# A change to a kernel

A Trainium2 kernel in raw Bass for eight cores. Each change is traced through the code before it is run; then its result is given, and at the end why.

## The inputs

From the reference program:

~~~python
kernel_name = 'mk_seq_preln_d1_jaxref_1024_b41d9e'
def setup_inputs(seed: int = 0):
    np.random.seed(seed)
    _w = jnp.asarray
    def _L0_attn_setup():
        import jax, jax.numpy as jnp
        import numpy as np
        BLOCK = 1024
        def _block_cumsum_flat(x):
            shape = x.shape
            flat = x.reshape(-1, BLOCK)
            y = jnp.cumsum(flat, axis=-1)
            return y.reshape(shape)
        key = jax.random.key(seed)
        k1, k2, k3 = jax.random.split(key, 3)
        b, s, h = (8, 4096, 1024)
        x = jax.random.normal(k1, (b, s, h), dtype=jnp.float32)
        bound = 1.0 / np.sqrt(h)
        W = jax.random.uniform(k2, (h, h), dtype=jnp.float32, minval=-bound, maxval=bound)
        bias = jax.random.uniform(k3, (h,), dtype=jnp.float32, minval=-bound, maxval=bound)
        return {'x': x, 'W': W, 'bias': bias}
    _L0_attn_in = _L0_attn_setup()
    def _L0_ffn_setup():
        import jax, jax.numpy as jnp
        import numpy as np
        D_IN, D_HID = (1024, 4096)
        def _ternary(key, shape):
            return jax.random.randint(key, shape, -1, 2).astype(jnp.float32)
        def _tlin(x, w, s):
            return jnp.einsum('bsi,oi->bso', x, w) * s
        key = jax.random.key(seed)
        ks = jax.random.split(key, 12)
        inv = lambda fan: 1.0 / np.sqrt(fan).astype(np.float32)
        return {'x': jax.random.normal(ks[0], (4, 2048, D_IN), dtype=jnp.float32), 'w1_w': _ternary(ks[1], (D_HID, D_IN)), 'w1_s': jax.random.uniform(ks[2], (D_HID,), dtype=jnp.float32) * inv(D_IN), 'w2_w': _ternary(ks[3], (D_HID, D_IN)), 'w2_s': jax.random.uniform(ks[4], (D_HID,), dtype=jnp.float32) * inv(D_IN), 'h1_w': _ternary(ks[5], (D_HID, D_HID)), 'h1_s': jax.random.uniform(ks[6], (D_HID,), dtype=jnp.float32) * inv(D_HID), 'h2_w': _ternary(ks[7], (D_HID, D_HID)), 'h2_s': jax.random.uniform(ks[8], (D_HID,), dtype=jnp.float32) * inv(D_HID), 'w3_w': _ternary(ks[9], (D_IN, D_HID)), 'w3_s': jax.random.uniform(ks[10], (D_IN,), dtype=jnp.float32) * inv(D_HID)}
    _L0_ffn_in = _L0_ffn_setup()
    _d = {
        "L0_attn_x": _L0_attn_in["x"],
        "L0_attn_W": _L0_attn_in["W"],
        "L0_attn_bias": _L0_attn_in["bias"],
        "L0_ffn_w1_w": _L0_ffn_in["w1_w"],
        "L0_ffn_w1_s": _L0_ffn_in["w1_s"],
        "L0_ffn_w2_w": _L0_ffn_in["w2_w"],
        "L0_ffn_w2_s": _L0_ffn_in["w2_s"],
        "L0_ffn_h1_w": _L0_ffn_in["h1_w"],
        "L0_ffn_h1_s": _L0_ffn_in["h1_s"],
        "L0_ffn_h2_w": _L0_ffn_in["h2_w"],
        "L0_ffn_h2_s": _L0_ffn_in["h2_s"],
        "L0_ffn_w3_w": _L0_ffn_in["w3_w"],
        "L0_ffn_w3_s": _L0_ffn_in["w3_s"],
    }
    _x0 = _d["L0_attn_x"]
    _d["L0_attn_x"] = jax.random.normal(jax.random.fold_in(jax.random.key(seed), 1), (8, 2048, 1024), dtype=_x0.dtype)
    del _x0
    return _d
~~~

## The kernel

This version passes the check below. Parts that the changes do not touch are left out, as marked.

~~~python
import numpy as np
import ml_dtypes
import concourse.bass as bass
import concourse.mybir as mybir
from contextlib import ExitStack
from concourse.bass_utils import run_bass_kernel_spmd
BF16NP = ml_dtypes.bfloat16
F32 = mybir.dt.float32
BF16 = mybir.dt.bfloat16
AF = mybir.ActivationFunctionType
ALU = mybir.AluOpType
ADD, SUB, MUL = ALU.add, ALU.subtract, ALU.mult
P = 128
C = 1024
HT = 512
NCH = 2
TPC = NCH * C
ND = 8
INV_D = 1.0 / 1024.0
EPS = 1e-5
ORDER = (1, 6, 5, 2, 7, 3, 4)
OPENS = {1: 1, 2: 1, 6: 6, 7: 6, 4: 6, 5: 5, 3: 5}
ORDER_FIRST = (1, 3, 2, 6, 5, 7, 4)
OPENS_FIRST = {1: 1, 2: 1, 6: 6, 7: 6, 4: 6, 5: 3, 3: 3}
SECOND_BANK = (5, 4)
NU = 52
NQ = 44
def first(n):
    return n % NU in (16, 32, 48)
def order_of(n):
    return ORDER_FIRST if first(n) else ORDER
def opener(n, p):
    return (OPENS_FIRST if first(n) else OPENS)[p]
def layer_of(i):
    return "w12" if i < 16 else "h1" if i < 32 else "h2" if i < 48 else "w3"
def group_of(n):
    c, i = divmod(n, NU)
    return NQ * c + (i // 2 if i < 16 else i - 8)
def last_unit(q):
    c, g = divmod(q, NQ)
    return NU * c + (2 * g + 1 if g < 8 else g + 8)
def doubled(n):
    c, i = divmod(n, NU)
    return (NU + 16) * c + (2 * (i + 1) if i < 16 else 16 + i + 1)
def pairs_upto(n):
    c, i = divmod(n, NU)
    return 16 * c + min(i + 1, 16)
def hidden_upto(n):
    c, i = divmod(n, NU)
    return 32 * c + max(0, min(i + 1, 48) - 16)
def outs_upto(n):
    c, i = divmod(n, NU)
    return 4 * c + max(0, i + 1 - 48)
def plain_upto(n):
    return n + 1 - outs_upto(n)
PLACES = {}
# ... lines 57 to 65 left out
NORM_PARTS = {3: (0, 1), 4: (1, 3), 5: (3, 4), 6: (4, 6), 8: (6, 8)}
SPILL_PARTS = ((0, 8), (8, 15))
H23_PARTS = {3: (8, 15, 16), 2: (8, 16), 1: (16,)}
T_NO = {}
# ... lines 70 to 76 left out
NEXT = {"w12": "h1", "h1": "h2", "h2": "w3"}
RHS = {1: "B11", 2: "B21", 3: "B22", 4: "T4", 5: "T1", 6: "T2", 7: "T3"}
def tensor_order():
    def norm(k, c):
        return [("LN", k, c, 0), ("LN", k, c, 1)]
    out = [("BIAS",), ("LN", 1, 0, 0)] + [("HH", 0, m) for m in range(4)] + [("LN", 1, 0, 1)]
    out += [("HH", 1, m) for m in range(3)] + norm(1, 1) + [("HH", 1, 3), ("H", 1, 0), ("H", 1, 1)] + norm(2, 0)
    out += [("H", 1, o) for o in range(2, 8)]
    for n in range(NCH * NU):
        out += [("P", n, p) for p in order_of(n)]
        if n == 1:
            out += norm(2, 1)
    return out
PE_AT = {k: i + 1 for i, k in enumerate(tensor_order())}
CHAINS = [k for k in tensor_order() if k[0] != "P" or opener(k[1], k[2]) == k[2]]
CHAIN_AT = {k: i for i, k in enumerate(CHAINS)}
def build_nc():
    nc = bass.Bass("TRN2", target_bir_lowering=False)
    def din(name, shape, dt=F32):
        return nc.dram_tensor(name, shape, dt, kind="ExternalInput").ap()
# ... lines 97 to 109 left out
    outT = nc.dram_tensor("outT", [1024, TPC], F32, kind="ExternalOutput").ap()
    x1d = nc.dram_tensor("x1d", [1024, TPC], F32, kind="Internal").ap()
    xnd = nc.dram_tensor("xnd", [P, 8192], BF16, kind="Internal").ap()
    sp12 = nc.dram_tensor("sp12", [P, 8192], BF16, kind="Internal").ap()
    sp22 = nc.dram_tensor("sp22", [P, 8192], BF16, kind="Internal").ap()
    with ExitStack() as stack:
        ec = stack.enter_context
        def sb(name, n, dt):
            return ec(nc.sbuf_tensor(name, [P, n], dt))
        def sem(name):
            return ec(nc.semaphore(name))
        sl = [sb("sl%d" % i, 8192, BF16) for i in range(9)]
        raw = [sb("raw%d" % i, 8192, BF16) for i in range(2)]
        sums = sb("sums", 3 * 2048, BF16)
        tmp = sb("tmp", 4096, F32)
        x_more = sb("x_more", HT, F32)
        ones_sb = sb("ones_sb", P, BF16)
        s1_sb = sb("s1_sb", 32, F32)
        s2_sb = sb("s2_sb", 32, F32)
        sh1_sb = sb("sh1_sb", 32, F32)
        sh2_sb = sb("sh2_sb", 32, F32)
        s3_sb = sb("s3_sb", 8, F32)
        bias_sb = sb("bias_sb", 8, F32)
        cst = sb("cst", 3, F32)
        ps = [ec(nc.psum_tensor("ps%d" % i, [P, C], F32)) for i in range(4)]
        s_const, s_brow = sem("s_const"), sem("s_brow")
        s_wl = [sem("s_wl%d" % i) for i in range(ND)]
        s_x0l = [[sem("s_x0l%d_%d" % (h, i)) for i in range(ND)] for h in range(2)]
        s_x1l = [sem("s_x1l%d" % i) for i in range(ND)]
        s_x1 = [sem("s_x1_%d" % c) for c in range(NCH)]
        s_xnst, s_xnld = sem("s_xnst"), sem("s_xnld")
        s_w = [[sem("s_w%d_%d" % (i, b)) for b in range(4)] for i in range(2)]
        s_st12 = [sem("s_st12_%d" % i) for i in range(2)]
        s_st22 = [sem("s_st22_%d" % i) for i in range(2)]
        s_b12 = [sem("s_b12_%d" % i) for i in range(2)]
        s_b22 = [sem("s_b22_%d" % i) for i in range(2)]
        s_rx = [[sem("s_rx%d_%d" % (t, i)) for i in range(4)] for t in range(2)]
        s_out = [sem("s_out%d" % i) for i in range(4)]
        s_pe = sem("s_pe")
        v_set, v_bsum, v_wcum, v_bias = sem("v_set"), sem("v_bsum"), sem("v_wcum"), sem("v_bias")
        v_xbf, v_var, v_xc, v_xn = sem("v_xbf"), sem("v_var"), sem("v_xc"), sem("v_xn")
        v_t, v_xh, v_x1 = sem("v_t"), sem("v_xh"), sem("v_x1")
        v_S = {k: sem("v_S%d" % k) for k in (1, 2, 3, 4)}
        v_T = {k: sem("v_T%d" % k) for k in (1, 2, 3, 4)}
        v_X = {k: sem("v_X%d" % k) for k in (1, 2, 3, 4)}
        v_uD = sem("v_uD")
        v_u2, v_q, v_c22, v_c12, v_c21 = sem("v_u2"), sem("v_q"), sem("v_c22"), sem("v_c12"), sem("v_c21")
        v_r12, v_r21, v_r22 = sem("v_r12"), sem("v_r21"), sem("v_r22")
        e_c11 = sem("e_c11")
        a_xbf, a_sq, a_cast, a_mbf, a_msq = sem("a_xbf"), sem("a_sq"), sem("a_cast"), sem("a_mbf"), sem("a_msq")
        a_ln, a_exp = sem("a_ln"), sem("a_exp")
        a_s1, a_s1s, a_g0, a_s22 = sem("a_s1"), sem("a_s1s"), sem("a_g0"), sem("a_s22")
        a_c22, a_c12, a_c21 = sem("a_c22"), sem("a_c12"), sem("a_c21")
        g_xc, g_u0, g_u1 = sem("g_xc"), sem("g_u0"), sem("g_u1")
        block = ec(nc.Block())
        def f32(t, lo, n):
            return t[:, lo // 2: lo // 2 + 2 * n].bitcast(F32)
        def x_t(c, i):
            return f32(sl[2 * c + i // 4], 4096 * (i % 4), C)
        def w_raw(i):
            return f32(sl[4 + i // 4], 4096 * (i % 4), C)
        def w_cum(i):
            return sl[6][:, i * C:(i + 1) * C]
        def xbf(c, i):
            return sl[7 + c][:, i * C:(i + 1) * C]
        def xb2(c, i):
            return sl[4 + c][:, i * C:(i + 1) * C]
        def sq(k, c, i):
            t = {(1, 0): raw[1], (1, 1): raw[0], (2, 0): raw[1], (2, 1): sl[0]}[k, c]
            return t[:, i * C:(i + 1) * C]
        def half(ap, h):
            return ap[:, h * HT:(h + 1) * HT]
        def msq(k, c, h):
            return f32(sl[8], 8192 + 2048 * h, HT) if (k, c) == (2, 1) else tmp[:, 2048 + 512 * h: 2560 + 512 * h]
        def var(k, c, h):
            if (k, c) == (2, 1):
                return f32(sl[8], 12288 + 2048 * h, HT)
            lo = C * (k == 1 and c == 1) + HT * h
            return tmp[:, lo:lo + HT]
        def root1(c):
            return tmp[:, C * c: C * c + C]
# ... lines 191 to 195 left out
        def blk(q, b):
            return raw[q % 2][:, b * 2048:(b + 1) * 2048]
        def ssum(k):
            return sums[:, {1: 0, 2: 1, 4: 2}[k] * 2048: {1: 0, 2: 1, 4: 2}[k] * 2048 + 2048]
        def lhs(q, p):
            if p in (1, 2, 4, 7):
                return blk(q, {1: 0, 2: 1, 7: 2, 4: 3}[p])
            return ssum({5: 1, 6: 2, 3: 4}[p])
        def x_blk(c, i, h, k0=0, k1=4):
            t = sl[PLACES[c, "h1"]["X"]]
            return t[:, (4 * i + k0) * C: (4 * i + k1) * C].rearrange("p (k t) -> p k t", t=C)[:, :, h * HT:(h + 1) * HT]
        def x_sum(c, k):
            t = sl[PLACES[c, "h1"]["XT"]]
            j = {2: 0, 3: 1, 4: 2}[k]
            return t[:, j * 2048:(j + 1) * 2048]
        def x_sum3(c, k):
            return x_sum(c, k).rearrange("p (k t) -> p k t", t=HT)
        def rhs_first(c, p, k):
            if p in (1, 2, 3, 5):
                i, h = {1: (0, 0), 2: (1, 0), 3: (1, 1), 5: (0, 1)}[p]
                return sl[PLACES[c, "h1"]["X"]][:, (4 * i + k) * C + h * HT: (4 * i + k) * C + (h + 1) * HT]
            return x_sum(c, {6: 2, 7: 3, 4: 4}[p])[:, k * HT:(k + 1) * HT]
        def opnd(c, layer, name, k0, k1=None):
            t = sl[PLACES[c, layer][name]]
            return t[:, k0 * HT:(k0 + 1 if k1 is None else k1) * HT]
        def big(c, j):
            return f32(sl[PLACES[c, "h1"]["T4"]], 4096 * j, C)
        def gate0_f(c):
            return big(c, 1)
        def s1_big(c):
            return big(c, 0)
        def u2_big(c):
            return big(c, 2)
        def q_big(c):
            return big(c, 3)
# ... lines 231 to 233 left out
        def stage12(k):
            return tmp[:, 256 * (k % 2): 256 * (k % 2) + 256].bitcast(BF16)
        def stage22(k):
            return tmp[:, 512 + 256 * (k % 2): 512 + 256 * (k % 2) + 256].bitcast(BF16)
        q_h, s1_h, u2_h = tmp[:, 1024:1536], tmp[:, 3072:3584], tmp[:, 3584:4096]
        def x_blocks(c, j):
            if j % 2 == 0:
                return [tmp[:, 512 * b: 512 * b + 512] for b in range(4)]
            t = sl[PLACES[c, "w3"]["free"][1]]
            return [x_more[:, :], tmp[:, 2560:3072], f32(t, 12288, HT), f32(t, 14336, HT)]
        s1_o, u2_o, q_o = tmp[:, 2048:2560], tmp[:, 3072:3584], tmp[:, 3584:4096]
        def bank(key):
            return ps[CHAIN_AT[key] % 4]
        def bank_of(n, p):
            return bank(("P", n, opener(n, p)))
        def one_bank(n, p):
            return half(bank_of(n, p), 1 if first(n) and p in SECOND_BANK else 0)
        def read_out(key):
            if key[0] == "BIAS":
# ... lines 253 to 267 left out
        def xbf_done(c, h, i):
            return (v_xbf, 8 + i + 1) if c else (a_xbf, i + 1) if h else (v_xbf, i + 1)
        def sq_no(k, c, h, i):
            return 8 * h + i + 1 if (k, c) == (1, 0) else 8 + 8 * (2 * (k - 1) + c) + i + 1
        def xc_no(k, c, i):
            return 8 * (2 * (k - 1) + c) + i + 1
        def ln_no(k, c, h):
            return 2 * {(1, 0): 0, (1, 1): 1, (2, 0): 2, (2, 1): 3}[k, c] + h + 1
        @block.sync
        def _(e):
            e.dma_start(out=brow, in_=biasr).then_inc(s_brow, 16)
            def load_half(h):
                for i in range(ND):
                    e.dma_start(out=half(x_t(0, i), h), in_=xT[i * P:(i + 1) * P, h * HT:(h + 1) * HT]
                                ).then_inc(s_x0l[h][i], 16)
# ... lines 283 to 288 left out
            for c in range(NCH):
                for i in range(ND):
                    e.wait_ge(v_x1, ND * c + i + 1)
                    e.dma_start(out=x1d[i * P:(i + 1) * P, c * C:(c + 1) * C], in_=x_t(c, i)).then_inc(s_x1[c], 16)
            e.wait_ge(v_xn, 16)
            e.dma_start(out=xnd, in_=sl[5][:, :]).then_inc(s_xnst, 16)
            def spill(n, k):
# ... lines 296 to 311 left out
                for t in range(2):
                    e.wait_ge(s_st22[t], 16 * ((done + 1 - t) // 2))
                e.wait_ge(s_pe, PE_AT["P", n, 6])
                for t, (k0, k1) in enumerate(SPILL_PARTS):
                    e.dma_start(out=opnd(c, nxt, "B22", k0, k1), in_=sp22[:, k0 * HT:k1 * HT]).then_inc(s_b22[t], 16)
            k = 0
            for c in range(NCH):
                for i in range(16, 48):
                    n = NU * c + i
                    spill(n, k)
                    k += i % 16 < 15
                    if i == 31:
                        for t in range(2):
                            e.wait_ge(s_b12[t], 16 * (2 * c + 1))
                            e.wait_ge(s_b22[t], 16 * (2 * c + 1))
                    if i == 47 and c == 0:
                        for t in range(2):
                            e.wait_ge(s_b12[t], 32)
                            e.wait_ge(s_b22[t], 32)
                def load_residual(j):
                    for b, (t, oh, h) in enumerate(zip(x_blocks(c, j), (0, 0, 1, 1), (0, 1, 0, 1))):
                        o = 4 * oh + j
                        e.dma_start(out=t, in_=x1d[o * P:(o + 1) * P, c * C + h * HT: c * C + (h + 1) * HT]
                                    ).then_inc(s_rx[j % 2][b], 16)
                for j in range(4):
                    n = NU * c + 48 + j
                    if j == 0:
                        e.wait_ge(a_c22, hidden_upto(n))
                        for c2 in range(c + 1):
                            e.wait_ge(s_x1[c2], 128)
                        for t2 in range(2):
                            e.wait_ge(s_st12[t2], 16 * 15 * (c + 1))
                            e.wait_ge(s_st22[t2], 16 * 15 * (c + 1))
                        load_residual(0)
                        e.wait_ge(s_pe, PE_AT["P", n - 1, 4])
                        load_residual(1)
                    elif j < 3:
                        for b in range(4):
                            e.wait_ge(s_out[b], 16 * (4 * c + j))
                        load_residual(j + 1)
                        if c == 0 and j == 1:
                            e.wait_ge(s_xnst, 16)
                            e.dma_start(out=sl[PLACES[1, "h1"]["X"]][:, :], in_=xnd).then_inc(s_xnld, 16)
                    x11, x12, x21, x22 = x_blocks(c, j)
                    for b, t, oh, h, ready, cnt in ((0, x11, 0, 0, e_c11, doubled(n)), (3, x22, 1, 1, v_c22, n + 1),
                                                    (1, x12, 0, 1, v_c12, n + 1), (2, x21, 1, 0, v_c21, n + 1)):
                        o = 4 * oh + j
                        e.wait_ge(ready, cnt)
                        e.dma_start(out=outT[o * P:(o + 1) * P, c * C + h * HT: c * C + (h + 1) * HT], in_=t
                                    ).then_inc(s_out[b], 16)
            for b in range(4):
                e.wait_ge(s_out[b], 16 * 8)
        @block.gpsimd
        def _(e):
            def load(q, b):
                c, g = divmod(q, NQ)
                src, r = (w12, g) if g < 8 else (h1w, g - 8) if g < 24 else (h2w, g - 24) if g < 40 else (w3w, g - 40)
                r = 4 * r + b
                e.dma_start(out=blk(q, b), in_=src[r * P:(r + 1) * P, :]).then_inc(s_w[q % 2][b], 16)
            def refill(q):
                if q + 2 >= NCH * NQ:
                    return
                n = last_unit(q)
                e.wait_ge(s_pe, PE_AT["P", n, 7])
                load(q + 2, 2)
                load(q + 2, 0)
                e.wait_ge(s_pe, PE_AT["P", n, 3])
                load(q + 2, 1)
                e.wait_ge(s_pe, PE_AT["P", n, 4])
                load(q + 2, 3)
            for i in range(ND):
                e.wait_ge(a_mbf, ln_no(1, 0, 0))
                e.tensor_tensor(half(xbf(0, i), 0), half(xbf(0, i), 0), half(mbf, 0), SUB).then_inc(g_xc, 1)
            e.wait_ge(s_pe, PE_AT["LN", 1, 1, 1])
            for b in (2, 3, 0, 1):
                load(0, b)
            e.wait_ge(s_pe, PE_AT["LN", 2, 0, 1])
            for b in (2, 3, 0, 1):
                load(1, b)
            for c in range(NCH):
                for p in range(16):
                    n = NU * c + p
                    if n == 0:
                        e.wait_ge(s_x1[0], 128)
                        e.wait_ge(s_x1[1], 128)
                    q = NQ * c + p // 2
                    if p % 2 == 1:
                        e.wait_ge(s_pe, PE_AT["P", n, 7])
                        load(q + 2, 2)
                        load(q + 2, 0)
                        e.wait_ge(s_pe, PE_AT["P", n, 3])
                        load(q + 2, 1)
                    e.wait_ge(v_c22, n + 1)
                    e.wait_ge(a_c12, hidden_upto(n) + 2 * pairs_upto(n))
                    for h, name in enumerate(("B12", "B22")):
                        e.tensor_tensor(opnd(c, "h1", name, p), half(gate1, h), half(c22_big, h), MUL).then_inc(g_u1, 1)
                    if p % 2 == 1:
                        e.wait_ge(s_pe, PE_AT["P", n, 4])
                        load(q + 2, 3)
                    e.wait_ge(v_c21, n + 1)
                    for h, name in enumerate(("B11", "B21")):
                        e.tensor_tensor(opnd(c, "h1", name, p), half(gate0, h), half(c21_big, h), MUL).then_inc(g_u0, 1)
                for i in range(16, NU):
                    refill(group_of(NU * c + i))
        @block.tensor
        def _(e):
            def wait_banks(key):
                if CHAIN_AT[key] >= 4:
                    e.wait_ge(*read_out(CHAINS[CHAIN_AT[key] - 4]))
            def bias_columns():
                e.wait_ge(v_bsum, 1)
                for t in range(ND):
                    m = e.matmul(bank(("BIAS",))[:, t:t + 1], bsum[:, t * P:(t + 1) * P], cst[0:1, 2:3], start=True, stop=True)
                m.then_inc(s_pe, 1)
# ... lines 426 to 440 left out
            def attn_tile(h, o, i):
                return e.matmul(half(bank(("HH", h, o // 2)), o % 2), w_cum(i)[:, o * P:(o + 1) * P], half(xbf(0, i), h),
                                start=(i == 0), stop=(i == ND - 1), skip_group_check=True)
            def attn_first():
                for i in range(ND):
                    e.wait_ge(v_wcum, i + 1)
                    e.wait_ge(g_xc, i + 1)
                    for o in range(ND):
                        if i == 0 and o % 2 == 0:
                            wait_banks(("HH", 0, o // 2))
                        m = attn_tile(0, o, i)
                        if i == ND - 1 and o % 2 == 1:
                            m.then_inc(s_pe, 1)
            def attn_second(j):
                wait_banks(("HH", 1, j))
                for i in range(ND):
                    if j == 0:
                        e.wait_ge(v_xc, xc_no(1, 0, i))
                    for o in (2 * j, 2 * j + 1):
                        m = attn_tile(1, o, i)
                m.then_inc(s_pe, 1)
            def attn(o):
                wait_banks(("H", 1, o))
                for i in range(ND):
                    if o == 0:
                        e.wait_ge(v_xc, xc_no(1, 1, i))
                    for h in range(2):
                        m = e.matmul(half(bank(("H", 1, o)), h), w_cum(i)[:, o * P:(o + 1) * P], half(xbf(1, i), h),
                                     start=(i == 0), stop=(i == ND - 1))
                m.then_inc(s_pe, 1)
            def weights_ready(n, p):
                q = group_of(n)
                if p in (1, 2, 4):
                    e.wait_ge(s_w[q % 2][{1: 0, 2: 1, 4: 3}[p]], 16 * (q // 2 + 1))
                else:
                    e.wait_ge(v_S[{5: 1, 6: 2, 7: 3, 3: 4}[p]], q + 1)
            def chain_ready(n, p):
                if p == opener(n, p):
                    wait_banks(("P", n, p))
                elif first(n) and p in SECOND_BANK:
                    pass
                elif p == 2:
                    e.wait_ge(a_s1, plain_upto(n))
                    if layer_of(n % NU) == "w3":
                        e.wait_ge(a_s1s, outs_upto(n))
                elif p == 7:
                    e.wait_ge(v_u2, n + 1)
                elif p == 3:
                    e.wait_ge(v_q, n + 1)
                else:
                    e.wait_ge(v_c22, n + 1)
            def first_layer(c, pr):
                n = NU * c + pr
                q = group_of(n)
                for p in ORDER:
                    weights_ready(n, p)
                    chain_ready(n, p)
                    if pr == 0 and p in (1, 2, 3):
                        if c == 0:
                            e.wait_ge(v_xn, ND)
                        else:
                            e.wait_ge(s_xnld, 16)
                    elif pr == 0:
                        e.wait_ge(v_X[{5: 1, 6: 2, 7: 3, 4: 4}[p]], c + 1)
                    for h in range(2):
                        for k in range(4):
                            j = ((2 * (pr % 2) + h) * 4 + k) * P
                            m = e.matmul(half(bank_of(n, p), h), lhs(q, p)[:, j:j + P], rhs_first(c, p, k),
                                         start=(p == opener(n, p) and k == 0), stop=(k == 3), skip_group_check=True)
                    m.then_inc(s_pe, 1)
            def operand_ready(n, p, k):
                c, i = divmod(n, NU)
                l = (i - 16) // 16
                if p == 4:
                    if k in (0, 8):
                        e.wait_ge(v_T[4], T_NO[4, c, l, k + 8])
                elif l == 0:
                    if k in (0, 15):
                        if p in (1, 2, 3):
                            e.wait_ge(g_u1 if p == 3 else g_u0, 2 * (16 * c + max(k + 1, 15)))
                        else:
                            t = {5: 1, 6: 2, 7: 3}[p]
                            e.wait_ge(v_T[t], T_NO[t, c, 0, max(k + 1, 15)])
                elif p == 1:
                    if k == 0:
                        e.wait_ge(e_c11, doubled(n - 1))
                elif p == 2:
                    if k in (0, 15):
                        e.wait_ge(a_c21, 32 * c + 16 * l - (k == 0))
                elif p == 3:
                    if k in (0, 8):
                        e.wait_ge(s_b22[k // 8], 16 * (2 * c + l))
                    if k == 15:
                        e.wait_ge(a_c22, 32 * c + 16 * l)
                elif p == 6:
                    if k in (0, 8):
                        e.wait_ge(v_T[2], T_NO[2, c, l, k + 8])
                elif k == 0:
                    t = {5: 1, 7: 3}[p]
                    e.wait_ge(v_T[t], T_NO[t, c, l, 16])
            def product(n, p, ks):
                c, i = divmod(n, NU)
                for k in ks:
                    if first(n):
                        operand_ready(n, p, k)
                    opens = p == opener(n, p) or (first(n) and p in SECOND_BANK)
                    m = e.matmul(one_bank(n, p), lhs(group_of(n), p)[:, k * P:(k + 1) * P],
                                 opnd(c, layer_of(i), RHS[p], k),
                                 start=(opens and k == 0), stop=(k == 15), skip_group_check=True)
                return m
            def unit(n):
# ... lines 552 to 579 left out
            for c in range(NCH):
                for pr in range(16):
                    first_layer(c, pr)
                    if c == 0 and pr == 1:
                        norm(2, 1, 0)
                        norm(2, 1, 1)
# ... lines 586 to 588 left out
        def _(e):
            def variance(k, c, h):
                e.wait_ge(a_msq, ln_no(k, c, h))
                e.scalar_tensor_tensor(var(k, c, h), half(bank(("LN", k, c, h)), 1), INV_D, msq(k, c, h), MUL, SUB
                                       ).then_inc(v_var, 1)
            def cast(c, i):
                if c == 0:
                    e.wait_ge(s_x0l[0][i], 16)
                    e.tensor_copy(half(xbf(0, i), 0), half(x_t(0, i), 0)).then_inc(v_xbf, 1)
                else:
                    e.wait_ge(s_x1l[i], 16)
                    e.tensor_copy(xbf(1, i), x_t(1, i)).then_inc(v_xbf, 1)
            def center_second(i):
                e.wait_ge(a_mbf, ln_no(1, 0, 1))
                e.tensor_sub(half(xbf(0, i), 1), half(xbf(0, i), 1), half(mbf, 1)).then_inc(v_xc, 1)
            def center(k, c, i):
                t = xbf(c, i) if k == 1 else xb2(c, i)
                e.wait_ge(a_mbf, ln_no(k, c, 1))
                e.tensor_sub(t, t, mbf).then_inc(v_xc, 1)
            def scaled(c, i):
                e.wait_ge(a_exp, ln_no(2, c, 1))
                e.wait_ge(v_xc, xc_no(2, c, i))
                e.tensor_mul(xb2(c, i), xb2(c, i), rbf[c]).then_inc(v_xn, 1)
            def residual_half(o, h):
                b, x = half(bank(("HH", h, o // 2)), o % 2), half(x_t(0, o), h)
                e.wait_ge(s_pe, PE_AT["HH", h, o // 2])
                if o == 0:
                    e.wait_ge(a_exp, ln_no(1, 0, h))
                    e.wait_ge(a_sq, sq_no(1, 0, h, ND - 1))
                    e.wait_ge(*xbf_done(0, h, ND - 1))
                e.tensor_tensor(b, b, half(root1(0), h), MUL).then_inc(v_t, 1)
                e.wait_ge(v_t, ND * h + o + 1)
                e.scalar_tensor_tensor(x, b, bias_sb[:, o:o + 1], x, ADD, ADD).then_inc(v_x1 if h else v_xh, 1)
            def residual(o):
                h = bank(("H", 1, o))
                e.wait_ge(s_pe, PE_AT["H", 1, o])
                if o == 0:
                    e.wait_ge(a_exp, ln_no(1, 1, 1))
                    e.wait_ge(a_sq, sq_no(1, 1, 1, ND - 1))
                    e.wait_ge(*xbf_done(1, 1, ND - 1))
                e.tensor_tensor(h[:, :], h[:, :], root1(1), MUL).then_inc(v_t, 1)
                e.wait_ge(v_t, 2 * ND + o + 1)
                e.scalar_tensor_tensor(x_t(1, o), h[:, :], bias_sb[:, o:o + 1], x_t(1, o), ADD, ADD).then_inc(v_x1, 1)
            def weight_sum(q, k):
                w = s_w[q % 2]
                n = last_unit(q - 1) if q else None
                if k == 1:
                    if q:
                        e.wait_ge(s_pe, PE_AT["P", n, 5])
                    e.wait_ge(w[2], 16 * (q // 2 + 1))
                    e.wait_ge(w[3], 16 * (q // 2 + 1))
                    e.tensor_tensor(ssum(1), blk(q, 2), blk(q, 3), ADD).then_inc(v_S[1], 1)
                elif k == 2:
                    if q:
                        e.wait_ge(s_pe, PE_AT["P", n, 6])
                    e.wait_ge(w[0], 16 * (q // 2 + 1))
                    e.wait_ge(v_S[1], q + 1)
                    e.tensor_tensor(ssum(2), ssum(1), blk(q, 0), SUB).then_inc(v_S[2], 1)
                elif k == 3:
                    e.wait_ge(v_S[1], q + 1)
                    e.wait_ge(w[0], 16 * (q // 2 + 1))
                    e.tensor_tensor(blk(q, 2), blk(q, 0), blk(q, 2), SUB).then_inc(v_S[3], 1)
                else:
                    if q:
                        e.wait_ge(s_pe, PE_AT["P", n, 3])
                    e.wait_ge(w[1], 16 * (q // 2 + 1))
                    e.wait_ge(v_S[2], q + 1)
                    e.tensor_tensor(ssum(4), blk(q, 1), ssum(2), SUB).then_inc(v_S[4], 1)
            def x_sums(c):
                if c == 0:
                    e.wait_ge(v_xn, 8)
                else:
                    e.wait_ge(s_xnld, 16)
                e.tensor_tensor(x_sum3(c, 3), x_blk(c, 1, 1), x_blk(c, 0, 1), SUB).then_inc(v_X[3], 1)
                e.wait_ge(v_X[3], c + 1)
                e.tensor_tensor(x_sum3(c, 2), x_sum3(c, 3), x_blk(c, 0, 0), ADD).then_inc(v_X[2], 1)
                e.tensor_tensor(x_blk(c, 0, 1), x_blk(c, 0, 1), x_blk(c, 0, 0), SUB).then_inc(v_X[1], 1)
                e.wait_ge(v_X[2], c + 1)
                e.tensor_tensor(x_sum3(c, 4), x_blk(c, 1, 0), x_sum3(c, 2), SUB).then_inc(v_X[4], 1)
            def t3(c, layer, k0, k1):
                e.tensor_tensor(opnd(c, layer, "T3", k0, k1), opnd(c, layer, "B22", k0, k1),
                                opnd(c, layer, "B12", k0, k1), SUB).then_inc(v_T[3], 1)
            def t2(c, layer, k0, k1, no):
                e.wait_ge(v_T[3], no)
                e.tensor_tensor(opnd(c, layer, "T2", k0, k1), opnd(c, layer, "T3", k0, k1),
                                opnd(c, layer, "B11", k0, k1), ADD).then_inc(v_T[2], 1)
            def t1(c, layer, k0, k1):
                e.tensor_tensor(opnd(c, layer, "T1", k0, k1), opnd(c, layer, "B12", k0, k1),
                                opnd(c, layer, "B11", k0, k1), SUB).then_inc(v_T[1], 1)
            def t4(c, l):
                layer = ("h1", "h2", "w3")[l]
                for k0, k1 in ((0, 8), (8, 16)):
                    e.tensor_tensor(opnd(c, layer, "T4", k0, k1), opnd(c, layer, "B21", k0, k1),
                                    opnd(c, layer, "T2", k0, k1), SUB).then_inc(v_T[4], 1)
            def first_layer(c, pr):
                n = NU * c + pr
                A, B, D = bank_of(n, 1), bank_of(n, 6), bank_of(n, 5)
                e.wait_ge(s_pe, PE_AT["P", n, 6])
                e.wait_ge(a_s1, plain_upto(n))
                if n:
                    e.wait_ge(a_c12, hidden_upto(n - 1) + 2 * pairs_upto(n - 1))
                e.tensor_tensor(u2_big(c), B[:, :], s1_big(c), ADD).then_inc(v_u2, 1)
                if pr == 0:
                    weight_sum(group_of(n), 3)
                e.wait_ge(s_pe, PE_AT["P", n, 5])
                e.tensor_tensor(q_big(c), D[:, :], s1_big(c), ADD).then_inc(v_q, 1)
                if pr % 2 == 0:
                    weight_sum(group_of(n), 4)
                else:
                    weight_sum(group_of(n) + 1, 1)
                e.wait_ge(s_pe, PE_AT["P", n, 7])
                e.wait_ge(v_q, n + 1)
                if n:
                    e.wait_ge(g_u1, 2 * pairs_upto(n - 1))
                if pr == 0 and c:
                    for b in range(4):
                        e.wait_ge(s_out[b], 64)
                e.tensor_tensor(c22_big, B[:, :], q_big(c), ADD).then_inc(v_c22, 1)
                if pr % 2:
                    weight_sum(group_of(n) + 1, 2)
                e.wait_ge(s_pe, PE_AT["P", n, 3])
                e.wait_ge(v_u2, n + 1)
                e.tensor_tensor(u2_big(c), D[:, :], u2_big(c), ADD).then_inc(v_c12, 1)
                e.wait_ge(s_pe, PE_AT["P", n, 4])
                if n:
                    e.wait_ge(g_u0, 2 * pairs_upto(n - 1))
                e.tensor_tensor(c21_big, B[:, :], s1_big(c), ADD).then_inc(v_c21, 1)
                if pr == 15:
                    weight_sum(group_of(n) + 1, 4)
                if pr % 2:
                    weight_sum(group_of(n) + 1, 3)
                for part in H1_PARTS.get(pr, []):
                    hidden_sums(c, *part)
                if pr == 15:
                    for part in H1_PARTS[16]:
                        hidden_sums(c, *part)
            def hidden_sums(c, t, k0, k1):
                e.wait_ge(g_u1, 2 * (16 * c + k1))
                e.wait_ge(g_u0, 2 * (16 * c + k1))
                if t == 3:
                    if k0 == 0 and c == 0:
                        e.wait_ge(s_xnst, 16)
                        e.wait_ge(s_pe, PE_AT["LN", 2, 1, 1])
                    t3(c, "h1", k0, k1)
                elif t == 2:
                    t2(c, "h1", k0, k1, T_NO[3, c, 0, k1])
                else:
                    e.wait_ge(v_T[2], T_NO[2, c, 0, k1])
                    t1(c, "h1", k0, k1)
            def hidden(n):
                c, i = divmod(n, NU)
                B, D = one_bank(n, 6), one_bank(n, 5)
# ... lines 741 to 814 left out
                e.wait_ge(v_c22, n + 1)
                e.tensor_tensor(s1_h, B2, s1_h, ADD).then_inc(v_c21, 1)
            def outputs(n):
                c, i = divmod(n, NU)
                j = i - 48
                A, B, D = (one_bank(n, p) for p in (1, 6, 5))
                x11, x12, x21, x22 = x_blocks(c, j)
                sa, sb_ = s3_sb[:, j:j + 1], s3_sb[:, 4 + j:5 + j]
                w = 16 * (2 * c + j // 2 + 1)
                q = group_of(n)
                e.wait_ge(s_pe, PE_AT["P", n, 6])
                e.wait_ge(a_s1s, outs_upto(n))
                e.wait_ge(v_c12, n)
                e.tensor_tensor(u2_o, B, s1_o, ADD).then_inc(v_u2, 1)
                weight_sum(q, 3)
                weight_sum(q, 4)
                e.wait_ge(s_pe, PE_AT["P", n, 5])
                e.wait_ge(v_c22, n)
                e.tensor_tensor(q_o, D, s1_o, ADD).then_inc(v_q, 1)
                e.wait_ge(s_pe, PE_AT["P", n, 2])
                e.wait_ge(s_rx[j % 2][0], w)
                e.scalar_tensor_tensor(x11, A, sa, x11, MUL, ADD).then_inc(e_c11, 1)
                e.wait_ge(s_rx[j % 2][3], w)
                e.wait_ge(v_q, n + 1)
                e.scalar_tensor_tensor(x22, q_o, sb_, x22, MUL, ADD).then_inc(v_r22, 1)
                e.wait_ge(s_rx[j % 2][1], w)
                e.wait_ge(v_u2, n + 1)
                e.scalar_tensor_tensor(x12, u2_o, sa, x12, MUL, ADD).then_inc(v_r12, 1)
                e.wait_ge(s_rx[j % 2][2], w)
                e.scalar_tensor_tensor(x21, s1_o, sb_, x21, MUL, ADD).then_inc(v_r21, 1)
                e.wait_ge(s_pe, PE_AT["P", n, 7])
                e.wait_ge(v_r22, outs_upto(n))
                e.scalar_tensor_tensor(x22, B, sb_, x22, MUL, ADD).then_inc(v_c22, 1)
                e.wait_ge(s_pe, PE_AT["P", n, 3])
                e.wait_ge(v_r12, outs_upto(n))
                e.scalar_tensor_tensor(x12, D, sa, x12, MUL, ADD).then_inc(v_c12, 1)
                if q + 1 < NCH * NQ:
                    weight_sum(q + 1, 1)
                    weight_sum(q + 1, 2)
                e.wait_ge(s_pe, PE_AT["P", n, 4])
                e.wait_ge(v_r21, outs_upto(n))
                e.scalar_tensor_tensor(x21, B, sb_, x21, MUL, ADD).then_inc(v_c21, 1)
                if c == 0 and j == 2:
                    x_sums(1)
            def outputs_first(n):
                c, i = divmod(n, NU)
                A, B, B2, D, D2 = (one_bank(n, p) for p in (1, 6, 4, 3, 5))
                x11, x12, x21, x22 = x_blocks(c, 0)
                sa, sb_ = s3_sb[:, 0:1], s3_sb[:, 4:5]
                w = 16 * (2 * c + 1)
                q = group_of(n)
                e.wait_ge(s_pe, PE_AT["P", n, 6])
                e.wait_ge(a_s1s, outs_upto(n))
                e.wait_ge(a_c12, hidden_upto(n) + 2 * pairs_upto(n))
                e.tensor_tensor(u2_o, B, s1_o, ADD).then_inc(v_u2, 1)
                e.wait_ge(s_rx[0][1], w)
                e.scalar_tensor_tensor(x12, D, sa, x12, MUL, ADD).then_inc(v_uD, 1)
                e.wait_ge(a_c21, hidden_upto(n))
                e.wait_ge(v_T[2], T_NO[2, c, 2, 16])
                t4(c, 2)
                e.wait_ge(s_rx[0][0], w)
                e.scalar_tensor_tensor(x11, A, sa, x11, MUL, ADD).then_inc(e_c11, 1)
                e.wait_ge(v_u2, n + 1)
                e.wait_ge(v_uD, 3 * (c + 1))
                e.scalar_tensor_tensor(x12, u2_o, sa, x12, MUL, ADD).then_inc(v_r12, 1)
                e.wait_ge(s_pe, PE_AT["P", n, 5])
                e.wait_ge(v_r12, outs_upto(n))
                e.scalar_tensor_tensor(x12, D2, sa, x12, MUL, ADD).then_inc(v_c12, 1)
                e.wait_ge(s_rx[0][3], w)
                e.scalar_tensor_tensor(x22, D2, sb_, x22, MUL, ADD).then_inc(v_r22, 1)
                e.wait_ge(s_pe, PE_AT["P", n, 7])
                e.tensor_tensor(q_o, B, s1_o, ADD).then_inc(v_q, 1)
                e.wait_ge(v_q, n + 1)
                e.wait_ge(v_r22, outs_upto(n))
                e.scalar_tensor_tensor(x22, q_o, sb_, x22, MUL, ADD).then_inc(v_c22, 1)
                e.wait_ge(s_rx[0][2], w)
                e.scalar_tensor_tensor(x21, q_o, sb_, x21, MUL, ADD).then_inc(v_r21, 1)
                weight_sum(q + 1, 1)
                weight_sum(q + 1, 2)
                e.wait_ge(s_pe, PE_AT["P", n, 4])
                e.wait_ge(v_r21, outs_upto(n))
                e.scalar_tensor_tensor(x21, B2, sb_, x21, MUL, ADD).then_inc(v_c21, 1)
# ... lines 897 to 918 left out
            for o in range(6, 8):
                residual_half(o, 0)
            for i in range(4):
                cast(1, i)
            for o in range(2):
                residual_half(o, 1)
            for i in range(4, 8):
                cast(1, i)
            for o in range(2, 6):
                residual_half(o, 1)
            for h in range(2):
                variance(1, 1, h)
            for i in range(ND):
                center(1, 1, i)
            for o in range(6, 8):
                residual_half(o, 1)
            residual(0)
            residual(1)
            e.wait_ge(v_wcum, ND)
            for k in (1, 2):
                weight_sum(0, k)
            e.wait_ge(v_x1, ND)
            for h in range(2):
                variance(2, 0, h)
            for i in range(ND):
                center(2, 0, i)
            done = 0
            for o in (2, 3, 4):
                residual(o)
                for i in range(done, (2, 5, 8)[o - 2]):
                    scaled(0, i)
                done = (2, 5, 8)[o - 2]
            residual(5)
            x_sums(0)
            residual(6)
            residual(7)
            e.wait_ge(s_const, 96)
            for c in range(NCH):
                for pr in range(16):
                    first_layer(c, pr)
                    if c == 0 and pr == 1:
                        for h in range(2):
                            variance(2, 1, h)
                    if c == 0 and pr in NORM_PARTS:
                        for i in range(*NORM_PARTS[pr]):
                            center(2, 1, i)
                        for i in range(*NORM_PARTS[pr]):
                            scaled(1, i)
                for i in range(16, NU):
                    n = NU * c + i
                    if i in (16, 32):
                        hidden_first(n)
                    elif i < 48:
                        hidden(n)
                    elif i == 48:
                        outputs_first(n)
                    else:
                        outputs(n)
        @block.scalar
        def _(e):
            for dst, src in ((ones_sb, ones_d), (s1_sb, s1c), (s2_sb, s2c), (sh1_sb, sh1c), (sh2_sb, sh2c), (s3_sb, s3c)):
                e.dma_start(out=dst[:, :], in_=src).then_inc(s_const, 16)
            e.wait_ge(v_set, 1)
            def square_half(i, h):
                e.wait_ge(s_x0l[h][i], 16)
                e.activation(half(sq(1, 0, i), h), half(x_t(0, i), h), AF.Square).then_inc(a_sq, 1)
            def square(k, c, i):
                e.activation(sq(k, c, i), x_t(c, i), AF.Square).then_inc(a_sq, 1)
            def cast2(c, o):
                e.wait_ge(v_x1, ND * c + o + 1)
                e.activation(xb2(c, o), x_t(c, o), AF.Copy).then_inc(a_cast, 1)
                square(2, c, o)
            def mean_of(k, c, h):
                S = half(bank(("LN", k, c, h)), 0)
                e.wait_ge(s_pe, PE_AT["LN", k, c, h])
                if (k, c) != (1, 0):
                    e.wait_ge(v_xc, xc_no(k, c, 0) - 1)
                    e.wait_ge(g_xc, ND)
                e.activation(half(mbf, h), S, AF.Copy, scale=INV_D).then_inc(a_mbf, 1)
                e.activation(msq(k, c, h), S, AF.Square, scale=INV_D).then_inc(a_msq, 1)
            def root(k, c, h):
                v = var(k, c, h)
                e.wait_ge(v_var, ln_no(k, c, h))
                e.activation(v, v, AF.Ln, bias=cst[:, 0:1]).then_inc(a_ln, 1)
                e.wait_ge(a_ln, ln_no(k, c, h))
                e.activation(v if k == 1 else half(rbf[c], h), v, AF.Exp, scale=cst[:, 1:2]).then_inc(a_exp, 1)
            def scale2(pr, h):
                return s2_sb[:, 2 * pr + h: 2 * pr + h + 1]
            def first_layer(c, pr):
                n = NU * c + pr
                A = bank_of(n, 1)
                e.wait_ge(s_pe, PE_AT["P", n, 1])
                if n:
                    e.wait_ge(v_u2, n)
                    e.wait_ge(v_c21, n)
                e.activation(s1_big(c), A[:, :], AF.Copy).then_inc(a_s1, 1)
                e.wait_ge(s_pe, PE_AT["P", n, 2])
                for h in range(2):
                    e.activation(half(gate0_f(c), h), half(A, h), AF.Silu,
                                 scale=s1_sb[:, 2 * pr + h: 2 * pr + h + 1]).then_inc(e_c11, 1)
                if n:
                    e.wait_ge(g_u0, 2 * pairs_upto(n - 1))
                e.wait_ge(e_c11, doubled(n))
                for h in range(2):
                    e.activation(half(gate0, h), half(gate0_f(c), h), AF.Copy, scale=scale2(pr, h)).then_inc(a_g0, 1)
                e.wait_ge(v_c22, n + 1)
                for h in range(2):
                    e.activation(half(c22_big, h), half(c22_big, h), AF.Copy, scale=scale2(pr, h)).then_inc(a_s22, 1)
                e.wait_ge(v_c12, n + 1)
                if n:
                    e.wait_ge(g_u1, 2 * pairs_upto(n - 1))
                for h in range(2):
                    e.activation(half(gate1, h), half(u2_big(c), h), AF.Silu,
                                 scale=s1_sb[:, 2 * pr + h: 2 * pr + h + 1]).then_inc(a_c12, 1)
            def hidden(n, k):
                c, i = divmod(n, NU)
                j = i % 16
                nxt = NEXT[layer_of(i)]
                A = one_bank(n, 1)
                sh = sh1_sb if i < 32 else sh2_sb
                lo, hi = sh[:, j:j + 1], sh[:, 16 + j:17 + j]
                e.wait_ge(s_pe, PE_AT["P", n, 1])
                if hidden_upto(n) > 1:
                    e.wait_ge(a_c21, hidden_upto(n) - 1)
                e.activation(s1_h, A, AF.Copy).then_inc(a_s1, 1)
                e.wait_ge(s_pe, PE_AT["P", n, 2])
                e.activation(opnd(c, nxt, "B11", j), A, AF.Gelu, scale=lo).then_inc(e_c11, 1)
                e.wait_ge(v_c22, n + 1)
                if i == 16:
                    e.wait_ge(g_u0, 32 * (c + 1))
                if j < 15 and k >= 2:
                    e.wait_ge(s_st22[k % 2], 16 * (k // 2))
                e.activation(stage22(k) if j < 15 else opnd(c, nxt, "B22", 15), q_h, AF.Gelu, scale=hi).then_inc(a_c22, 1)
                e.wait_ge(v_c12, n + 1)
                if j < 15 and k >= 2:
                    e.wait_ge(s_st12[k % 2], 16 * (k // 2))
                e.activation(stage12(k) if j < 15 else opnd(c, nxt, "B12", 15), u2_h, AF.Gelu, scale=lo).then_inc(a_c12, 1)
                e.wait_ge(v_c21, n + 1)
                e.activation(opnd(c, nxt, "B21", j), s1_h, AF.Gelu, scale=hi).then_inc(a_c21, 1)
            def outputs(n):
                j = n % NU - 48
                A = one_bank(n, 1)
                e.wait_ge(s_pe, PE_AT["P", n, 1])
                e.wait_ge(v_c21, n)
                e.activation(s1_o, A, AF.Copy).then_inc(a_s1s, 1)
# ... lines 1064 to 1093 left out
            for c in range(NCH):
                for pr in range(16):
                    first_layer(c, pr)
                    if c == 0 and pr == 0:
                        for o in range(5, ND):
                            cast2(1, o)
                    if c == 0 and pr == 1:
                        for h in range(2):
                            mean_of(2, 1, h)
                    if c == 0 and pr == 2:
                        for h in range(2):
                            root(2, 1, h)
# ... lines 1106 to 1111 left out
_NC_CACHE = None
def kernel(L0_attn_x, L0_attn_W, L0_attn_bias,
# ... lines 1114 to 1129 left out
    def col(s, n):
        return asc(np.asarray(s, np.float32).reshape(n, P).T)
# ... lines 1132 to 1136 left out
    if _NC_CACHE is None:
        _NC_CACHE = build_nc()
# ... lines 1139 to 1149 left out
~~~

## The check

Each version is built for the chip and then run in the instruction-level simulator with its race detector on. The run must end, and the outputs must be finite and agree with the reference within bounds. A version can fail by a data race, a semaphore race, a deadlock, NaN or inf, wrong values, a read of memory that it has not written, or a refusal by the build. The simulator fills memory that was never written with NaN and refuses most reads of bytes that still belong to an earlier tile. The race detector takes semaphore waits and drains, with what follows from them, as order. Queue order serves between TensorE's matmuls and transposes, except in the row-tile case below; on another engine it does not order a compute instruction's write after an earlier compute instruction's read, whatever the distance. It also counts as data races, when nothing orders them, two engines on one PSUM bank and 32-partition quadrant, reads included; two matmuls from different row tiles of one tiling mode into one bank and quadrant; and two Pool instructions in which different Q7 cores both read or both write the same 16 partitions, the cores being counted from each operand's start partition. A wait on an engine's compute instruction covers its earlier compute instructions. Most reads of SBUF or PSUM bytes last written under another tensor's name are refused, padding included.

## Change 1, to the kernel above

~~~diff
--- before.py
+++ after.py
@@ -342,6 +342,9 @@
                         for t2 in range(2):
                             e.wait_ge(s_st12[t2], 16 * 15 * (c + 1))
                             e.wait_ge(s_st22[t2], 16 * 15 * (c + 1))
+                        if c:
+                            for b in range(4):
+                                e.wait_ge(s_out[b], 64)
                         load_residual(0)
                         e.wait_ge(s_pe, PE_AT["P", n - 1, 4])
                         load_residual(1)
@@ -349,7 +352,7 @@
                         for b in range(4):
                             e.wait_ge(s_out[b], 16 * (4 * c + j))
                         load_residual(j + 1)
-                        if c == 0 and j == 1:
+                        if c == 0 and j == 2:
                             e.wait_ge(s_xnst, 16)
                             e.dma_start(out=sl[PLACES[1, "h1"]["X"]][:, :], in_=xnd).then_inc(s_xnld, 16)
                     x11, x12, x21, x22 = x_blocks(c, j)
@@ -654,17 +657,23 @@
                     e.wait_ge(w[1], 16 * (q // 2 + 1))
                     e.wait_ge(v_S[2], q + 1)
                     e.tensor_tensor(ssum(4), blk(q, 1), ssum(2), SUB).then_inc(v_S[4], 1)
-            def x_sums(c):
-                if c == 0:
-                    e.wait_ge(v_xn, 8)
-                else:
-                    e.wait_ge(s_xnld, 16)
-                e.tensor_tensor(x_sum3(c, 3), x_blk(c, 1, 1), x_blk(c, 0, 1), SUB).then_inc(v_X[3], 1)
-                e.wait_ge(v_X[3], c + 1)
-                e.tensor_tensor(x_sum3(c, 2), x_sum3(c, 3), x_blk(c, 0, 0), ADD).then_inc(v_X[2], 1)
-                e.tensor_tensor(x_blk(c, 0, 1), x_blk(c, 0, 1), x_blk(c, 0, 0), SUB).then_inc(v_X[1], 1)
-                e.wait_ge(v_X[2], c + 1)
-                e.tensor_tensor(x_sum3(c, 4), x_blk(c, 1, 0), x_sum3(c, 2), SUB).then_inc(v_X[4], 1)
+            def x_sums(c, ks):
+                for k in ks:
+                    if k == 3:
+                        if c == 0:
+                            e.wait_ge(v_xn, 8)
+                        else:
+                            e.wait_ge(s_xnld, 16)
+                        out, t, u, op = x_sum3(c, 3), x_blk(c, 1, 1), x_blk(c, 0, 1), SUB
+                    elif k == 2:
+                        e.wait_ge(v_X[3], c + 1)
+                        out, t, u, op = x_sum3(c, 2), x_sum3(c, 3), x_blk(c, 0, 0), ADD
+                    elif k == 1:
+                        out, t, u, op = x_blk(c, 0, 1), x_blk(c, 0, 1), x_blk(c, 0, 0), SUB
+                    else:
+                        e.wait_ge(v_X[2], c + 1)
+                        out, t, u, op = x_sum3(c, 4), x_blk(c, 1, 0), x_sum3(c, 2), SUB
+                    e.tensor_tensor(out, t, u, op).then_inc(v_X[k], 1)
             def t3(c, layer, k0, k1):
                 e.tensor_tensor(opnd(c, layer, "T3", k0, k1), opnd(c, layer, "B22", k0, k1),
                                 opnd(c, layer, "B12", k0, k1), SUB).then_inc(v_T[3], 1)
@@ -702,7 +711,7 @@
                     e.wait_ge(g_u1, 2 * pairs_upto(n - 1))
                 if pr == 0 and c:
                     for b in range(4):
-                        e.wait_ge(s_out[b], 64)
+                        e.wait_ge(s_out[b], 48)
                 e.tensor_tensor(c22_big, B[:, :], q_big(c), ADD).then_inc(v_c22, 1)
                 if pr % 2:
                     weight_sum(group_of(n) + 1, 2)
@@ -845,17 +854,21 @@
                 e.wait_ge(s_pe, PE_AT["P", n, 7])
                 e.wait_ge(v_r22, outs_upto(n))
                 e.scalar_tensor_tensor(x22, B, sb_, x22, MUL, ADD).then_inc(v_c22, 1)
+                if c == 0 and j == 3:
+                    x_sums(1, (3, 2))
                 e.wait_ge(s_pe, PE_AT["P", n, 3])
                 e.wait_ge(v_r12, outs_upto(n))
                 e.scalar_tensor_tensor(x12, D, sa, x12, MUL, ADD).then_inc(v_c12, 1)
                 if q + 1 < NCH * NQ:
                     weight_sum(q + 1, 1)
                     weight_sum(q + 1, 2)
+                if c == 0 and j == 3:
+                    x_sums(1, (1,))
                 e.wait_ge(s_pe, PE_AT["P", n, 4])
                 e.wait_ge(v_r21, outs_upto(n))
                 e.scalar_tensor_tensor(x21, B, sb_, x21, MUL, ADD).then_inc(v_c21, 1)
-                if c == 0 and j == 2:
-                    x_sums(1)
+                if c == 0 and j == 3:
+                    x_sums(1, (4,))
             def outputs_first(n):
                 c, i = divmod(n, NU)
                 A, B, B2, D, D2 = (one_bank(n, p) for p in (1, 6, 4, 3, 5))
@@ -949,7 +962,7 @@
                     scaled(0, i)
                 done = (2, 5, 8)[o - 2]
             residual(5)
-            x_sums(0)
+            x_sums(0, (3, 2, 1, 4))
             residual(6)
             residual(7)
             e.wait_ge(s_const, 96)
@@ -1027,6 +1040,8 @@
                 e.wait_ge(v_c12, n + 1)
                 if n:
                     e.wait_ge(g_u1, 2 * pairs_upto(n - 1))
+                if c and pr == 0:
+                    e.wait_ge(s_out[1], 64)
                 for h in range(2):
                     e.activation(half(gate1, h), half(u2_big(c), h), AF.Silu,
                                  scale=s1_sb[:, 2 * pr + h: 2 * pr + h + 1]).then_inc(a_c12, 1)
~~~

### Trace

1. The hunks in order.
 (a) sync, c=1, j=0: four new waits `s_out[b]` >= 64 before `load_residual(0)`.
 (b) sync, c=0: the load of `xnd` into the X slot of chunk 1 moves from j=1 to j=2.
 (c) `x_sums(c, ks)` becomes a loop over selected sums; same operands, `v_X` increments.
 (d) vector, n=52: the waits before the `c22_big` write drop from `s_out[b]` >= 64 to >= 48.
 (e) vector `outputs`: `x_sums(1)` leaves the end of j=2 and is spread through j=3 as (3,2), (1,), (4,).
 (f) the chunk 0 call passes (3, 2, 1, 4).
 (g) scalar, n=52: a new wait `s_out[1]` >= 64 before the `gate1` activations.

2. Hunk (a). By c=1, j=0 (n=100) sync has issued four stores per block, each adding 16, so `s_out[b]` can reach 64. Sync itself issues the fifth, after this wait. So 64 means exactly that all four stores of chunk 0 landed. Can it hang? The j=3 stores wait `e_c11` doubled(51), and `v_c22`, `v_c12`, `v_c21` >= 52, which vector increments in outputs(51), long before. It closes as a sound wait.

3. Hunk (b). At c=0, j=2 sync waits `s_out[b]` >= 32, issues `load_residual(3)`, waits `s_xnst` >= 16, issues the load of `xnd`, then issues the stores of j=2. Question: can a reader come too early? Vector k=3 of c=1 waits `s_xnld` >= 16, and tensor products 1, 2, 3 of n=52 wait the same; there is one increment of 16. The write only becomes later, so earlier readers of that slot have had more time. The placement table is left out, but on the printed lines no later access to the slot appears before its `s_xnld` wait, apart from what `PLACES` may hide.

4. Hunks (c) and (f). For c=0 the calls are 3, 2, 1, 4, as before: wait `v_xn` >= 8, write k=3; wait `v_X[3]` >= 1, write k=2; write k=1 in place; wait `v_X[2]` >= 1, write k=4. The in-place k=1 overwrites `x_blk(c, 0, 1)`, which k=3 read; the `v_X[3]` wait in front of k=2 covers that read. k=2 reads `x_blk(c, 0, 0)`, which k=1 only reads. The tuples sum to the same four operations, all bf16 SBUF on vector, legal.

5. Hunk (e), for n=51. After the x22 write vector runs k=3 (wait `s_xnld` >= 16) and k=2 (wait `v_X[3]` >= 2), then x12, weight sums, k=1, and after x21 k=4 (wait `v_X[2]` >= 2). Does it deadlock? The load of `xnd` was issued by sync at j=2 before the stores of j=2, and depends on `s_out` >= 32 only, which comes from stores of j=0 and 1. Tensor in unit 51 needs nothing from `v_X`. It closes.
 Memory: the sums take elements 0 to 6144 of the XT slot. The odd residual blocks take `f32(t, 12288, HT)` and `f32(t, 14336, HT)`, elements 6144 to 7168 and 7168 to 8192. Should the two share a slot, they are disjoint.

6. Hunk (g). Scalar waits `s_out[1]` >= 64 at n=52. All four stores of block 1 total 64, and the fifth is far off: it needs unit 100. The j=3 store of block 1 needs `v_c12` >= 52, from outputs(51), so no cycle. This wait tells that `gate1` covers block 1 of odd j, `tmp[:, 2560:3072]`; the definition itself is left out.

7. Hunk (d), the lowered count. Vector, before `c22_big` at n=52, now waits `s_out[b]` >= 48 for b in 0..3. The intent reads as: stores j=0, 1, 2 have landed, while j=3 may still be in flight. Question: which increments can make 48?
 Trip j=0: sync issues store 0; `s_out` goes to 16. Trip j=1: waits 16, issues store 1. Trip j=2: waits 32, loads, issues store 2. Trip j=3: the branch `elif j < 3` is not taken, so there is no wait on `s_out`; sync waits only `e_c11`, `v_c22`, `v_c12`, `v_c21` of n=51 and issues store 3 on the same `s_out[b]`.

8. Does anything make store 2 complete before store 3 is issued? Store 3 of block 0 needs `e_c11` of outputs(51). That instruction waits `s_pe`, and `s_rx[1][0]` for the load of j=3; that load was issued after `s_out` >= 32, before store 2. The x_sums(1) wait on `s_xnld` also names a transfer issued before store 2. The `c12`, `c21` and `c22` instructions of n=51 wait `v_r*`, `s_pe` and weights; none names `s_out`. So stores 2 and 3 can be in flight together on each block's semaphore.

9. Does the queue order them? Both are issued from sync. The Trainium skill's DMA page says that completion is not FIFO per issuing engine, and that when two DMAs in flight share one semaphore, a wait for the first one's total can pass on increments of the second. So 48 can be met by 32 plus any mix of the 16 from store 2 and the 16 from store 3. The former 64 had no such choice, being the whole sum of everything issued.

10. Is it already possible at the wait? Vector reaches it after outputs(51) and after products 1, 6, 5 and 7 of n=52, so store 3 of all blocks may have been issued and counted. Nothing on vector precludes it. The rest of the code avoids this form: `s_st12` and `s_rx` alternate by parity, and sync waits for `s_b12` in full at i=31.

11. The data behind it: even j uses `tmp[:, 0:2048]` for its blocks, so store 2 reads those bytes. `c22_big` and `c21_big` are defined in left-out lines; the guard in front of `c22_big` points there, without proof. If so, the same ambiguity would leave a write against store 2's read unordered. That would follow from the wait, not stand apart from it.

12. Remaining places. Store 3 of blocks 0, 2 and 3 reads `x_more` and elements 6144 to 8192 of a slot; who next writes those early in chunk 1 depends on `PLACES`, left out. The next residual loads of odd j are behind the new wait of hunk (a).

13. Weighing. Moved sums, moved load and the waits for 64 close. The wait for 48 does not: two transfers unordered with each other can supply its count on every block, a property of the code independent of timing. The forecast is a semaphore race at `s_out[b]` >= 48, with a possible data race on `tmp` as its consequence. The remaining doubt is whether the detector grants order to two transfers of one queue.

Verdict before the run: it fails with a semaphore race (chance of passing: 13 in 100).

### Result

The version failed with a semaphore race.

~~~text
SemaphoreRace: DVE (I-15296) waits for semaphore $162 s_out0 >= 48, which can be met by SP (I-311) (incremented it to 48) and also by SP (I-319) (incremented it to 64): on hardware the wait may pass after either.
~~~

## Trying a fix

Steps 7 to 10 found it: I-311, reaching 48, is chunk 0's third store and I-319, reaching 64, its fourth. Sync must order the fourth after 48. The lowered count also dropped cover for blocks 0, 2 and 3, so scalar's wait for 64 needs every block.

~~~diff
--- before.py
+++ after.py
@@ -356,4 +356,7 @@
                             e.wait_ge(s_xnst, 16)
                             e.dma_start(out=sl[PLACES[1, "h1"]["X"]][:, :], in_=xnd).then_inc(s_xnld, 16)
+                    elif c == 0:
+                        for b in range(4):
+                            e.wait_ge(s_out[b], 48)
                     x11, x12, x21, x22 = x_blocks(c, j)
                     for b, t, oh, h, ready, cnt in ((0, x11, 0, 0, e_c11, doubled(n)), (3, x22, 1, 1, v_c22, n + 1),
@@ -1042,5 +1045,6 @@
                     e.wait_ge(g_u1, 2 * pairs_upto(n - 1))
                 if c and pr == 0:
-                    e.wait_ge(s_out[1], 64)
+                    for b in range(4):
+                        e.wait_ge(s_out[b], 64)
                 for h in range(2):
                     e.activation(half(gate1, h), half(u2_big(c), h), AF.Silu,
~~~

Each fourth store now follows the three increments that make 48, so its own increment cannot stand in for them. Scalar's 64 is the total of chunk 0, and the fifth store is issued after sync's own wait for 64. All awaited stores depend only on work that comes before unit 52, so no cycle appears. Left-out definitions may still hide a buffer overwritten before scalar's wait; that is the main remaining risk. Chance of passing: 88 in 100.

The patched version passed the check.

The run confirms that the 48 is no longer ambiguous; the patched version was not run on a chip. The cost is that store 3 of chunk 0 no longer overlaps store 2. The scalar loop adds more order than shown needed: "needs every block" is false for block 0, since `x_more` is next written behind sync's own wait for 64. For blocks 2 and 3 it guesses at `PLACES`. No run tested it alone.

## Why change 1 failed

The deciding rule is in the message and on the Trainium skill's DMA page: DMAs in flight together on one semaphore complete in no fixed order, and their partial counts mix. Before the change the wait for 64 was the sum of everything issued until then, so no choice existed. On a chip the wait could pass with store 2 still reading its blocks; the definition of `c22_big` is left out, so the damaged bytes are likely, not shown (not run).

The trace in hindsight. Steps 7 to 9 decided it, by the missing `s_out` wait at j=3. Two steps have false words. Step 5 says of the load of `xnd` that it "depends on `s_out` >= 32 only"; the printed code has `e.wait_ge(s_xnst, 16)` directly before it, as step 3 itself lists, so it needs both. The conclusion there is unaffected. Step 12 is also wrong to let the next writer of `x_more` depend on `PLACES`: on the printed lines `x_more` is a buffer of its own, next written by `load_residual(1)` of chunk 1, behind sync's wait for 64.

Recounted: four stores give 64, the fifth is issued in unit 100, and three sums of 2048 end at element 6144.

Step 3 rests partly on `PLACES`; steps 6, 11 and 12 rest on left-out definitions. The closing doubt, whether two transfers of one queue count as ordered, is settled for this case: one queue does not order the completion counts of its transfers, and the checker reported the two as alternatives. The patched version supplies it with sync's wait for 48 before store 3.

To carry over. When a wait on a DMA semaphore is lowered below the total issued so far, check that every increment the wait does not count comes either after the wait or after all the increments that it does count. The counted transfers need no order among themselves. Where neither holds, make the issuer wait for that count before it issues the next transfer, or give the overlapping transfers separate semaphores.
